# Attention parts added to the residual rows by an accumulating DMA on the GpSimd queue, with the staging buffer removed

A Trainium2 kernel in raw Bass, reviewed for correctness before it was run.

## The reference

~~~python
import numpy as np
import jax
import jax.numpy as jnp
def _softmax(x, axis=-1):
    return jax.nn.softmax(x, axis=axis)
def _gelu(x):
    return jax.nn.gelu(x, approximate=True)
def _silu(x):
    return jax.nn.silu(x)
def _sigmoid(x):
    return jax.nn.sigmoid(x)
def _layernorm(x, axis=-1, eps=1e-05):
    m = jnp.mean(x, axis=axis, keepdims=True)
    v = jnp.var(x, axis=axis, keepdims=True)
    return (x - m) / jnp.sqrt(v + eps)
def _scatter_add(tgt, idx, src, axis=0):
    return tgt.at[idx].add(src)
def _segment_sum(src, seg, n):
    return jax.ops.segment_sum(src, seg, n)
kernel_name = 'mk_xattn_ffn_d1_seqx_r2_340537'
def setup_inputs(seed: int=0):
    np.random.seed(seed)
    _w = jnp.asarray
    def _rec_inputs():
        import jax
        import jax.numpy as jnp
        _rk = jax.random.key(seed)
        x = -0.000125 + 0.9999 * jax.random.normal(jax.random.fold_in(_rk, 1), (8, 512, 2048), jnp.float32)
        _lenS = 512 - jax.random.randint(jax.random.fold_in(_rk, 7), (8,), 0, max(1, 512 // 4) + 1, jnp.int32)
        _lenS2 = 512 - jax.random.randint(jax.random.fold_in(_rk, 8), (8,), 0, max(1, 512 // 4) + 1, jnp.int32)
        _ctx_4096P = jax.random.normal(jax.random.fold_in(_rk, 11), (8, 16, 2048), jnp.float32)
        _ctx_4096c = jax.random.dirichlet(jax.random.fold_in(_rk, 511), 0.3 * jnp.ones((16,), jnp.float32), (8, 512))
        _ctx_4096t = jnp.einsum('bsk,bkd->bsd', _ctx_4096c, _ctx_4096P)
        _ctx_4096t = _ctx_4096t * jax.lax.rsqrt(jnp.mean(jnp.square(_ctx_4096t)) + 1e-12) * 0.953939
        ctx_4096 = -1.52775e-05 + 0.999936 * (_ctx_4096t + 0.3 * jax.random.normal(jax.random.fold_in(_rk, 611), (8, 512, 2048), jnp.float32))
        return (x, ctx_4096)
    x, ctx_4096 = _rec_inputs()
    def _L0_xattn_setup():
        import jax, jax.numpy as jnp
        import numpy as np
        H = 8
        C = 2
        def _autocorrelation(Q, K, V):
            B, L, D = Q.shape
            d = D // H
            q = Q.reshape(B, L, H, d).transpose(0, 2, 1, 3)
            k = K.reshape(B, L, H, d).transpose(0, 2, 1, 3)
            v = V.reshape(B, L, H, d).transpose(0, 2, 1, 3)
            qf = jnp.fft.fft(q, axis=2)
            kf = jnp.fft.fft(k, axis=2)
            corr = jnp.fft.ifft(qf * jnp.conj(kf), axis=2).real
            topk = int(C * np.log(L))
            w, idx = jax.lax.top_k(corr.transpose(0, 1, 3, 2), topk)
            w = jax.nn.softmax(w, axis=-1)
            pos = jnp.arange(L)[:, None]
            out = jnp.zeros_like(v)
            for i in range(topk):
                g = jnp.minimum(idx[:, :, None, :, i] + pos, L - 1)
                out = out + w[:, :, None, :, i] * jnp.take_along_axis(v, g, axis=2)
            return out.transpose(0, 2, 1, 3).reshape(B, L, D)
        key = jax.random.key(seed)
        k1, k2, k3 = jax.random.split(key, 3)
        B, L, D = (16, 256, 2048)
        Q = jax.random.normal(k1, (B, L, D), dtype=jnp.float32)
        K = jax.random.normal(k2, (B, L, D), dtype=jnp.float32)
        V = jax.random.normal(k3, (B, L, D), dtype=jnp.float32)
        return {'Q': Q, 'K': K, 'V': V}
    _L0_xattn_all = _L0_xattn_setup()
    _L0_xattn_in = {k: v for k, v in _L0_xattn_all.items() if k in ()}
    del _L0_xattn_all
    def _L0_ffn_setup():
        import jax, jax.numpy as jnp
        import numpy as np
        key = jax.random.key(seed)
        k = jax.random.split(key, 6)
        x = jax.random.normal(k[0], (4, 1024, 2048), jnp.float32)
        W = jax.random.normal(k[1], (2048, 2048), jnp.float32) * 0.02
        bias = jax.random.normal(k[2], (2048,), jnp.float32) * 0.02
        A = jax.random.normal(k[3], (16, 16, 2048), jnp.float32) * 0.02
        Bf = jax.random.normal(k[4], (16, 2048, 16), jnp.float32) * 0.02
        coeffs = jax.random.uniform(k[5], (16,), jnp.float32)
        scales = jnp.full((16,), 0.5, jnp.float32)
        return {'x': x, 'W': W, 'bias': bias, 'A': A, 'Bf': Bf, 'coeffs': coeffs, 'scales': scales}
    _L0_ffn_all = _L0_ffn_setup()
    _L0_ffn_in = {k: v for k, v in _L0_ffn_all.items() if k in ('W', 'bias', 'A', 'Bf', 'coeffs', 'scales')}
    del _L0_ffn_all
    return {'x': x, 'ctx_4096': ctx_4096, 'L0_ffn_W': _L0_ffn_in['W'], 'L0_ffn_bias': _L0_ffn_in['bias'], 'L0_ffn_A': _L0_ffn_in['A'], 'L0_ffn_Bf': _L0_ffn_in['Bf'], 'L0_ffn_coeffs': _L0_ffn_in['coeffs'], 'L0_ffn_scales': _L0_ffn_in['scales']}
def reference(x, ctx_4096, L0_ffn_W, L0_ffn_bias, L0_ffn_A, L0_ffn_Bf, L0_ffn_coeffs, L0_ffn_scales):
    import jax
    import jax.numpy as jnp
    def _L0_xattn_ref(Q, K, V):
        import jax, jax.numpy as jnp
        import numpy as np
        H = 8
        C = 2
        def _autocorrelation(Q, K, V):
            B, L, D = Q.shape
            d = D // H
            q = Q.reshape(B, L, H, d).transpose(0, 2, 1, 3)
            k = K.reshape(B, L, H, d).transpose(0, 2, 1, 3)
            v = V.reshape(B, L, H, d).transpose(0, 2, 1, 3)
            qf = jnp.fft.fft(q, axis=2)
            kf = jnp.fft.fft(k, axis=2)
            corr = jnp.fft.ifft(qf * jnp.conj(kf), axis=2).real
            topk = int(C * np.log(L))
            w, idx = jax.lax.top_k(corr.transpose(0, 1, 3, 2), topk)
            w = jax.nn.softmax(w, axis=-1)
            pos = jnp.arange(L)[:, None]
            out = jnp.zeros_like(v)
            for i in range(topk):
                g = jnp.minimum(idx[:, :, None, :, i] + pos, L - 1)
                out = out + w[:, :, None, :, i] * jnp.take_along_axis(v, g, axis=2)
            return out.transpose(0, 2, 1, 3).reshape(B, L, D)
        return _autocorrelation(Q, K, V)
    def _L0_ffn_ref(x, W, bias, A, Bf, coeffs, scales):
        import jax, jax.numpy as jnp
        import numpy as np
        out = jnp.einsum('bsd,od->bso', x, W) + bias
        xa = jnp.einsum('bsd,erd->ebsr', x, A)
        w = coeffs * scales
        upd = jnp.einsum('ebsr,eor,e->bso', xa, Bf, w)
        return out + upd
    x = x + _L0_xattn_ref(_layernorm(x, axis=-1), ctx_4096, ctx_4096)
    x = x + _L0_ffn_ref(_layernorm(x, axis=-1), L0_ffn_W, L0_ffn_bias, L0_ffn_A, L0_ffn_Bf, L0_ffn_coeffs, L0_ffn_scales)
    return x
_drawn_inputs = setup_inputs
def setup_inputs(seed=0):
    import zlib
    import numpy as np
    out = dict(_drawn_inputs(seed))
    spreads = {'L0_ffn_scales': (0.5, 0.6)}
    factors = {'L0_ffn_bias': 4.778, 'L0_ffn_coeffs': 2.712}
    for name, (base, spread) in spreads.items():
        noise = np.random.default_rng([zlib.crc32(name.encode()), seed]).standard_normal(out[name].shape)
        drawn = base * np.exp(spread * noise) if base else spread * noise
        out[name] = jnp.asarray(drawn.astype(out[name].dtype))
    for name, factor in factors.items():
        out[name] = (out[name] * factor).astype(out[name].dtype)
    return out
~~~

## The kernel before

This version passed the check below.

Parts that the change does not touch are left out, as marked.

~~~python
from contextlib import ExitStack
import numpy as np
import concourse.bass as bass
from concourse import mybir
F32 = mybir.dt.float32
F16 = mybir.dt.float16
I32 = mybir.dt.int32
ALU = mybir.AluOpType
ACT = mybir.ActivationFunctionType
AX = mybir.AxisListType
T = 128
BATCH, L, D = 8, 512, 2048
TB = L // T
WC = 512
CH = 256
CHUNKS = D // CH
N = BATCH * CHUNKS
SUB = CH // T
XB, VB, LB = 3, 2, 5
LAG, KQ, WR = 14, 4, 3
UNFOLD_FROM = 8
PW, PREPARED = 4, 8
TOPK = int(2 * np.log(L))
KEPT2 = TOPK - 8
NEG = -3.0e38
EPS = 1e-5
ROWS = BATCH * L
TILES = ROWS // T
OT = D // T
DB = D // T
EXPERTS, RANK = 16, 16
ER = EXPERTS * RANK // T
W_SCALE = 2.0 ** 14
H_SCALE = 2.0 ** 10
LAG_SCALE = 2.0 ** 12
EXP_BITS = 0x7F800000
INV_BITS = 0x7F000000
ROOT_BITS = 0x5F3759DF
LINKS, TILE_LINKS, ROOT_LINKS = 12, 9, 14
# ... lines 40 to 120 left out
class Shared:
    def __init__(self, nc, ctx, x, values, consts):
        sb = lambda name, shape, dt=F32: ctx.enter_context(nc.sbuf_tensor(name, shape, dt))
        sem = lambda name: ctx.enter_context(nc.semaphore(name))
# ... lines 125 to 150 left out
def columns_of(n):
    return slice((n % CHUNKS) * CH, (n % CHUNKS + 1) * CH)
def chunk_of(dram, n):
    return dram[n // CHUNKS, :, columns_of(n)].rearrange("(k p) d -> p k d", p=T)
def parts_of(dram, n):
    return dram[n // CHUNKS, :, :, columns_of(n)].rearrange("k p d -> p k d")
def last_row_of(dram, n):
    return dram[n // CHUNKS, 3 * T, columns_of(n)]
def flow(nc, shared, x, W, A, Bf, coeffs, scales, parts, x1s, hrow, bias, whi, wlo, wscale, out):
    x_rows = x.rearrange("b l d -> (b l) d")
    stat, fold, lag_mat, inv, outm = shared.stat, shared.fold, shared.lags, shared.inv, shared.outm
    xs, vs, last = shared.xs, shared.vs, shared.last
    part_rows = parts.rearrange("b k p d -> (b k p) d")
    windows = CHUNKS * (BATCH - 1) + LAG + CHUNKS
    with ExitStack() as ctx:
        sb = lambda name, shape, dt=F32: ctx.enter_context(nc.sbuf_tensor(name, shape, dt))
        sem = lambda name: ctx.enter_context(nc.semaphore(name))
        mix = sb("p_mix", [T, ER])
        mix2 = sb("p_mix2", [T, ER])
        sums_w = [sb(f"p_sums{i}", [T, 1]) for i in range(2)]
        floor2 = sb("p_floor2", [T, 1])
        inverse2 = sb("p_inverse2", [T, 1])
        up = [sb(f"p_up{i}", [T, 1]) for i in range(2)]
        down = sb("p_down", [T, OT])
        x_mv = sb("p_mv", [T, TB, 2])
        with ExitStack() as early:
            pre = lambda name, shape, dt=F32: early.enter_context(nc.sbuf_tensor(name, shape, dt))
            a_sb = pre("p_a", [T, ER, D])
            bt_sb = pre("p_bt", [T, ER, D])
            w_sb = pre("p_w", [T, PW, D])
            p_hi = [pre(f"p_hi{i}", [T, D], F16) for i in range(2)]
            p_lo = [pre(f"p_lo{i}", [T, D], F16) for i in range(2)]
            p_hi_t = [pre(f"p_hi_t{i}", [T, DB, T], F16) for i in range(2)]
            p_lo_t = pre("p_lo_t", [T, DB, T], F16)
        b_in_sb = w_sb[:, 2:4, :].rearrange("p a d -> p (a d)").rearrange("p (e i r) -> p e i r", e=EXPERTS, i=OT)
        attn = sb("f_attn", [T, D])
        row_hi = sb("f_rowhi", [T, D], F16)
        row_lo = sb("f_rowlo", [T, D], F16)
        w_hi = [sb(f"f_whi{i}", [T, TB, KQ, T], F16) for i in range(WR)]
        w_lo = [sb(f"f_wlo{i}", [T, TB, KQ, T], F16) for i in range(WR)]
        h_hi = [sb(f"f_hhi{i}", [T, KQ, L], F16) for i in range(4)]
        h_lo = [sb(f"f_hlo{i}", [T, KQ, L], F16) for i in range(4)]
        y = sb("f_y", [T, TB, WC])
        x1p = sb("f_x1p", [T, TB, WC])
        scale_sb = sb("f_scale", [T, WC])
        bias_sb = sb("f_bias", [T, WC])
        f_bn = sb("f_bn", [T, 4, 6])
        f_mv = sb("f_mv", [T, 2])
        f_veps, f_root, f_sq, f_gain, f_shift = (
            sb(f"f_{name}", [T, 1]) for name in ("veps", "root", "sq", "gain", "shift"))
        rows = [sb(f"a_rows{i}", [T, D]) for i in range(2)]
        row_sums, minus_mean, squares = (sb(f"a_{name}", [T, 2 * TB]) for name in ("row_sums", "minus_mean", "squares"))
        root = sb("a_root", [T, TB])
        s_veps, s_root, s_sq, eps4, three_halves = (
# ... lines 205 to 207 left out
        idle = sb("a_idle", [1, 8])
        tq = sb("a_tq", [T, TB, CH])
        tv = sb("a_tv", [T, TB, CH])
        vu = [sb(f"a_vu{i}", [T, 2, 6, CH]) for i in range(2)]
        vk = [vu[i][:, 0, :, :] for i in range(2)]
        uk = [vu[i][:, 1, :, :] for i in range(2)]
        prod = sb("a_prod", [T, 4, CH])
        zu = sb("a_zu", [T, 4, CH])
        zvf = sb("a_zvf", [T, 2, 4, CH])
        zv, zf = zvf[:, 0, :, :], zvf[:, 1, :, :]
        tu = sb("a_tu", [T, 4, CH])
        twf = sb("a_twf", [T, 2, 4, CH])
        tw, tf = twf[:, 0, :, :], twf[:, 1, :, :]
        term = tf
# ... lines 222 to 225 left out
        b_sb = [zu[:, :, :], zv[:, :, :], zf[:, :, :], tu[:, :, :]]
        so = sb("a_so", [T, TB, CH])
        ident = so[:, 0, 0:T]
        twice = sb("a_twice", [T, CH])
        skew = side
        x_bn = [side[:, 0, 24 * i:24 * (i + 1)].rearrange("p (a s) -> p a s", s=6) for i in range(TB)]
# ... lines 232 to 236 left out
        ps = ctx.enter_context(nc.psum_tensor("a_ps", [T, 4, 2, CH], F32))
        f_ps = ctx.enter_context(nc.psum_tensor("f_ps", [T, TB, WC], F32))
# ... lines 239 to 290 left out
        f_raised = sem("a_f_raised")
        parts_out = sem("a_parts_out")
        rows_in = [sem(f"a_rows_in{i}") for i in range(2)]
        rows_summed = sem("a_rows_summed")
# ... lines 295 to 306 left out
        b_weighted = sem("p_b_weighted")
        delta_mm = sem("p_delta_mm")
        pw_added = sem("p_w_added")
        pw_link = sem("p_link")
        pw_scale_known = sem("p_w_scale_known")
        pw_scaled = sem("p_w_scaled")
        p_hi_done = sem("p_hi_done")
        p_lo_done = sem("p_lo_done")
        pw_summed = sem("p_w_summed")
        p_hi_turned = sem("p_hi_turned")
        p_lo_turned = sem("p_lo_turned")
        p_hi_out = sem("p_hi_out")
        p_lo_out = sem("p_lo_out")
        scale_out = sem("p_scale_out")
        x_bn_done = sem("p_bn_done")
        x_mv_done = sem("p_mv_done")
        x_var_done = sem("p_var_done")
        x_link = sem("p_x_link")
        w_in = [sem(f"f_w_in{i}") for i in range(WR)]
        w_read = sem("f_w_read")
        h_in = [sem(f"f_h_in{i}") for i in range(4)]
        h_out = sem("f_h_out")
        x1_out = sem("f_x1_out")
        attn_in = sem("f_attn_in")
        row_added = sem("f_row_added")
        bn_done = sem("f_bn_done")
        mv_done = sem("f_mv_done")
        f_var_done = sem("f_var_done")
        f_link = sem("f_link")
        f_gain_done = sem("f_gain_done")
        f_shift_done = sem("f_shift_done")
        h_done = sem("f_h_done")
        hi_done = sem("f_hi_done")
        hi_copied = sem("f_hi_copied")
        lo_done = sem("f_lo_done")
        product_mm = sem("f_product_mm")
        y_done = sem("f_y_done")
        y_added = sem("f_y_added")
        x1p_in = sem("f_x1p_in")
        scale_in = sem("f_scale_in")
        bias_in = sem("f_bias_in")
        bias_added = sem("f_bias_added")
        out_out = sem("f_out_out")
        block = ctx.enter_context(nc.Block())
        def stats_tile(w):
            if 1 <= w <= 4:
                return w - 1
            if w >= 5 and (w - 5) % CHUNKS < 4 and (w - 5) // CHUNKS < BATCH - 2:
                return TB * ((w - 5) // CHUNKS + 1) + (w - 5) % CHUNKS
            return None
        def rows_job(w):
            return sum(stats_tile(i) is not None or row_tile(i) is not None for i in range(w % 2, w + 1, 2))
        def row_tile(w):
            if w >= 9 and (w - 9) % CHUNKS < 4 and (w - 9) // CHUNKS < BATCH:
                return TB * ((w - 9) // CHUNKS) + (w - 9) % CHUNKS
            return None
        def product_window(w):
            b, i = divmod(w - LAG, CHUNKS)
            return (b, i) if 0 <= b < BATCH else None
        def folded_once(n):
            return UNFOLD_FROM <= n < LAG
        def turned_by_dma(n):
            at = product_window(n)
            return n < N and at is not None
        def halved_odd(n):
            return turned_by_dma(n)
# ... lines 373 to 376 left out
        def finished_group(w):
            at = product_window(w - 1)
            return 4 * at[0] + at[1] // 2 if at and at[1] % 2 else None
        @block.sync
        def _(sp):
            def load_x(n):
                if n < N:
                    at_least(sp, q_mm, 2 * (n - XB + 1))
                    shared.load_x(sp, n)
            def load_v(n):
                if n >= N:
                    return
                at_least(sp, v_mm, 2 * (n - VB + 1))
                at_least(sp, z_added, n - LB + 1)
                shared.load_v(sp, n)
            def load_rows(w):
                m, r = stats_tile(w), row_tile(w)
                if m is None and r is None:
                    return
                at_least(sp, rows_done, sum(stats_tile(i) is not None for i in range(w - 1)))
                at_least(sp, lo_done, sum(row_tile(i) is not None for i in range(w - 1)))
                at_least(sp, pw_summed, 2 * min(w - 2, PREPARED))
                source = r if m is None else m + TB
                sp.dma_start(rows[w % 2][:, :], x_rows[source * T:(source + 1) * T, :]).then_inc(rows_in[w % 2], 16)
            def load_attn(r, early):
                if r >= TILES:
                    return
                at_least(sp, row_added, r)
                if r == 0 and early:
                    sp.wait_ge(delta_mm, TB * OT)
                cols = slice(0, D) if r % TB else slice(0, D - CH) if early else slice(D - CH, D)
                sp.wait_ge(parts_out, 16 * (CHUNKS * (r // TB + 1) - (r % TB == 0 and early)))
                sp.dma_start(attn[:, cols], part_rows[r * T:(r + 1) * T, cols]).then_inc(attn_in, 16)
            def store_parts(n):
                sp.wait_ge(out_moved, n + 1)
                sp.dma_start(parts_of(parts, n), so[:, :, :]).then_inc(parts_out, 16)
            def turn_weights(n):
                at_least(sp, w0_mm, 2 * n)
                for part, written in enumerate((scaled, w_low)):
                    sp.wait_ge(written, SUB * (n + 1))
                    sp.dma_start_transpose(w_lag[:, part, :, :], w_row[:, part, :, :].rearrange("p g l -> p (g l)")
                                           ).then_inc(w_dma, 16)
            def store_x1(w, r):
                sp.wait_ge(row_added, r + 1)
                sp.dma_start(x1s[r * T:(r + 1) * T, :], rows[w % 2][:, :]).then_inc(x1_out, 16)
            def store_h(r):
                sp.wait_ge(hi_done, r + 1)
                sp.dma_start(hrow[0, r * T:(r + 1) * T, :], row_hi[:, :]).then_inc(h_out, 16)
                sp.wait_ge(lo_done, r + 1)
                sp.dma_start(hrow[1, r * T:(r + 1) * T, :], row_lo[:, :]).then_inc(h_out, 16)
            def unit_read(u):
                g, q = u // 4, u % 4
                if u < 0:
                    return
                if q == 3:
                    sp.wait_ge(product_mm, TB * (g + 1))
                else:
                    sp.wait_ge(w_read, 3 * g + q + 1)
            def load_weights(u):
                if u >= 16 * BATCH:
                    return
                unit_read(u - WR)
# ... lines 439 to 442 left out
            def load_h(b, q):
                if b >= BATCH:
                    return
                unit_read(16 * (b - 1) + 12 + q)
                sp.wait_ge(h_out, 32 * TB * (b + 1))
                cols = slice(q * KQ * T, (q + 1) * KQ * T)
                for dst, part in ((h_hi, 0), (h_lo, 1)):
                    sp.dma_start_transpose(dst[q][:, :, :], hrow[part, b * L:(b + 1) * L, cols]).then_inc(h_in[q], 16)
            def load_group(g):
                if g >= 4 * BATCH:
                    return
                b, cols = g // 4, slice(g % 4 * WC, (g % 4 + 1) * WC)
                at_least(sp, y_done, TB * g)
                sp.dma_start(scale_sb[:, :], wscale[cols].partition_broadcast(T)).then_inc(scale_in, 16)
                at_least(sp, bias_added, g)
                sp.dma_start(bias_sb[:, :], bias[cols].partition_broadcast(T)).then_inc(bias_in, 16)
                at_least(sp, out_out, 16 * g)
                sp.wait_ge(x1_out, 16 * TB * (b + 1))
                sp.dma_start(x1p[:, :, :], x1s[b * L:(b + 1) * L, cols].rearrange("(i p) d -> p i d", p=T)
                             ).then_inc(x1p_in, 16)
            def store_group(g):
                b, cols = g // 4, slice(g % 4 * WC, (g % 4 + 1) * WC)
                if g == 4 * BATCH - 1:
                    for t in range(TB):
                        sp.wait_ge(y_added, TB * g + t + 1)
                        sp.dma_start(out[b, t * T:(t + 1) * T, cols], x1p[:, t, :]).then_inc(out_out, 16)
                    return
                sp.wait_ge(y_added, TB * (g + 1))
                sp.dma_start(out[b, :, cols].rearrange("(i p) d -> p i d", p=T), x1p[:, :, :]).then_inc(out_out, 16)
            def load_tile(n):
                if n >= OT:
# ... lines 474 to 499 left out
            def load_first_rows(k, dst):
                sp.dma_start(dst, x_rows[k * T:(k + 1) * T, :]).then_inc(px_in[k], 16)
            load_first_rows(0, rows[0][:, :])
            load_first_rows(1, rows[1][:, :])
            load_first_rows(2, w_sb[:, 0, :])
            load_first_rows(3, w_sb[:, 1, :])
# ... lines 506 to 511 left out
            shared.load_x(sp, 1)
            sp.dma_start(b_in_sb, Bf.rearrange("e (p i) r -> p e (i r)", i=OT)).then_inc(b_in, 16)
            per = EXPERTS // ER
            for h in range(ER):
                for vec, dst in ((coeffs, mix), (scales, mix2)):
                    part = vec[h * per:(h + 1) * per].unsqueeze(1).broadcast_to([per, RANK])
                    sp.dma_start(dst[:, h:h + 1], part.unsqueeze(2)).then_inc(mix_in, 16)
            load_x(2)
            sp.dma_start(a_sb[:, :, :], A.rearrange("(h e) r d -> (e r) h d", h=ER)).then_inc(a_in, 16)
            for n in range(2):
                load_tile(n)
            load_rows(1)
            load_v(2)
            for n in range(2, PW):
                load_tile(n)
            for w in range(windows + 1):
                r, g, at = row_tile(w), finished_group(w), product_window(w)
                made = 1 < w <= PREPARED + 1
                unit = 2 * (w - LAG)
                if 0 < w <= PREPARED:
                    load_rows(w + 1)
                load_x(w + 3)
                if r is not None and r % TB == 0:
                    load_attn(r, False)
                if made:
                    turn_high(2 * w - 4)
                if at:
                    load_weights(unit + 2)
                if at and at[1] == 0 and at[0] > 0:
                    for q in range(2, 4):
                        load_h(at[0], q)
                if g is not None:
                    store_group(g)
                    load_group(g + 1)
                if row_tile(w - 1) is not None:
                    store_h(row_tile(w - 1))
                if w > PREPARED:
                    load_rows(w + 1)
                if at and at[1] == 7:
                    for q in range(2):
                        load_h(at[0] + 1, q)
                if r is not None:
                    store_x1(w, r)
                    if r % TB < TB - 1:
                        load_attn(r + 1, True)
                if made:
                    store_high(2 * w - 4)
                    turn_low(2 * w - 4)
                    load_tile(2 * w - 4 + PW)
                    turn_high(2 * w - 3)
                    store_low(2 * w - 4)
                if w == LAG - 1:
                    sp.wait_ge(p_hi_out, 16 * OT)
                    sp.wait_ge(p_lo_out, 16 * OT)
                    sp.wait_ge(scale_out, 16 * OT)
                    load_weights(0)
                    load_weights(1)
                    load_group(0)
                if turned_by_dma(w):
                    turn_weights(w)
                if at:
                    load_weights(unit + 3)
                load_v(w + 3)
                if w == LAG - 1:
                    for q in range(4):
                        load_h(0, q)
                if made:
                    store_high(2 * w - 3)
                if 1 < w <= PREPARED:
                    turn_low(2 * w - 3)
                    load_tile(2 * w - 3 + PW)
                    store_low(2 * w - 3)
                if w == PREPARED + 2:
                    turn_low(OT - 1)
                    store_low(OT - 1)
                if PREPARED + 1 <= w < PREPARED + 1 + TB:
                    for n in range(TB * (w - PREPARED - 1), TB * (w - PREPARED)):
                        sp.dma_start(wscale[n * T:(n + 1) * T].unsqueeze(1), down[:, n:n + 1]).then_inc(scale_out, 16)
                if 1 <= w <= N:
                    store_parts(w - 1)
                if w >= CHUNKS and w % CHUNKS == 0 and w // CHUNKS <= BATCH:
                    load_attn(TB * (w // CHUNKS - 1), True)
            sp.wait_ge(out_out, 16 * (4 * BATCH - 1 + TB))
        @block.tensor
        def _(pe):
            def fold_matmul(pair, j, k, source):
                return nc.tensor.matmul(ps[:, pair, j, :], fold[:, k, :], source, start=True, stop=True)
            def fold_two(pair, j, terms):
                for i, (k, source) in enumerate(terms):
                    mm = nc.tensor.matmul(ps[:, pair, j, :], fold[:, k, :], source, start=(i == 0), stop=(i == 1))
                return mm
            def values(n):
                pe.wait_ge(v_folded, n + 1)
                at_least(pe, w0_used, 2 * (n - 1))
                if folded_once(n):
                    fold_two(2, 0, ((0, tv[:, 0, :]), (0, tv[:, 1, :])))
                    fold_two(2, 1, ((2, tv[:, 2, :]), (4, tv[:, 3, :]))).then_inc(v_mm, 1)
                    fold_two(3, 0, ((1, tv[:, 2, :]), (1, tv[:, 3, :])))
                    fold_two(3, 1, ((3, tv[:, 0, :]), (5, tv[:, 1, :]))).then_inc(v_mm, 1)
                    return
# ... lines 612 to 623 left out
            def queries(n):
                pe.wait_ge(q_folded, n + 1)
                q = xs[n % XB]
                if n < 2:
                    pe.wait_ge(u_moved, n + 1)
                else:
                    pe.wait_ge(out_moved, n - 1)
                fold_matmul(2, 0, 0, q[:, 0, :])
# ... lines 632 to 636 left out
            def lags(pair, h, mm_done):
                sums, differences = 2 * h, 2 * h + 1
                for k in range(2):
                    for cls in range(2):
                        main = sums if cls == k else differences
                        out = ps[:, pair + k, cls, :]
                        extra = cls == 0
# ... lines 644 to 736 left out
            def delta(n, j):
                at_least(pe, pw_added, TB * (n - 1) + j + 1)
                for h in range(ER):
                    mm = nc.tensor.matmul(f_ps[:, j, :], bt_sb[:, h, n * T:(n + 1) * T],
                                          a_sb[:, h, j * WC:(j + 1) * WC], start=(h == 0), stop=(h == ER - 1))
                mm.then_inc(delta_mm, 1)
            def fill(w, at, i):
                if i < 3 and 1 <= w <= PREPARED:
# ... lines 745 to 791 left out
        def _(act):
# ... lines 793 to 887 left out
            def row_high(w, r):
                act.wait_ge(h_done, r + 1)
                at_least(act, h_out, 32 * r)
                copy(row_hi[:, :], rows[w % 2][:, :]).then_inc(hi_done, 1)
                if r < TB:
                    act.wait_ge(hi_done, r + 1)
# ... lines 894 to 964 left out
        def _(pool):
# ... lines 966 to 969 left out
            def fold_values(n):
                if n >= N:
                    return
                v = vs[n % VB]
                pool.wait_ge(shared.v_in[n % VB], 16 * (n // VB + 1))
                at_least(pool, u_mm, 2 * n)
                by_half = pairs(v[:, :, :])
                nc.gpsimd.tensor_tensor(tv[:, 0:2, :], by_half[:, 0], by_half[:, 1], ALU.add).then_inc(v_paired, 1)
                pool.wait_ge(v_paired, n + 1)
                pool.wait_ge(doubled, n + 1)
                add(tv[:, 0:2, :], twice[:, :].unsqueeze(1).broadcast_to([T, 2, CH]), ALU.subtract
                    ).then_inc(v_lowered, 1)
                pool.wait_ge(v_lowered, n + 1)
                halved = nc.gpsimd.tensor_tensor(tv[:, 2:4, :], by_half[:, 0], by_half[:, 1], ALU.subtract)
                if folded_once(n):
                    halved.then_inc(v_folded, 1)
                    return
                halved.then_inc(v_halved, 1)
                pool.wait_ge(v_halved, n + 1 - sum(folded_once(i) for i in range(n)))
                by_half = pairs(tv[:, :, :])
                nc.gpsimd.tensor_tensor(v[:, 0:2, :], by_half[:, 0], by_half[:, 1], ALU.add)
                nc.gpsimd.tensor_tensor(v[:, 2:4, :], by_half[:, 0], by_half[:, 1], ALU.subtract
                                        ).then_inc(v_folded, 1)
            def fold_queries(n):
                if n >= N:
                    return
                q = xs[n % XB]
                pool.wait_ge(q_normed, n + 1)
                at_least(pool, q_folded, n)
                nc.gpsimd.tensor_tensor(tq[:, 0:2, :], q[:, 0:2, :], q[:, 2:4, :], ALU.add)
                nc.gpsimd.tensor_tensor(tq[:, 2:4, :], q[:, 0:2, :], q[:, 2:4, :], ALU.subtract
                                        ).then_inc(q_halved, 1)
                pool.wait_ge(q_halved, n + 1)
                by_half = pairs(tq[:, :, :])
                nc.gpsimd.tensor_tensor(q[:, 0:2, :], by_half[:, 0], by_half[:, 1], ALU.add)
                nc.gpsimd.tensor_tensor(q[:, 2:4, :], by_half[:, 0], by_half[:, 1], ALU.subtract
                                        ).then_inc(q_folded, 1)
            def add_products(n):
                pool.wait_ge(q_used, 2 * (n + 1))
                add(prod[:, 0:2, :], term[:, 0:2, :], ALU.add).then_inc(prod_added, 1)
                nc.gpsimd.tensor_tensor(prod[:, 2:4, :], term[:, 2:4, :], prod[:, 2:4, :], ALU.subtract
                                        ).then_inc(prod_added, 1)
            def add_upper(n):
                pool.wait_ge(w1_used, 2 * (n + 1))
                add(zu[:, 2:4, :], tu[:, 2:4, :], ALU.subtract)
                pool.wait_ge(u_raised, n + 1)
                add(zu[:, 0:2, :], tu[:, 0:2, :], ALU.add).then_inc(zu_added, 1)
            def add_lower(n):
                pool.wait_ge(w0_used, 2 * (n + 1))
                add(zv[:, 0:2, :], tw[:, 0:2, :], ALU.add)
                add(zv[:, 2:4, :], tw[:, 2:4, :], ALU.subtract).then_inc(z_paired, 1)
                add(zf[:, 2:4, :], tf[:, 2:4, :], ALU.subtract)
                pool.wait_ge(f_raised, n + 1)
                add(zf[:, 0:2, :], tf[:, 0:2, :], ALU.add)
                pool.wait_ge(z_paired, n + 1)
                pool.wait_ge(zu_added, n + 1)
                add(zu[:, 0:2, :], zv[:, 0:2, :], ALU.add)
                add(zu[:, 2:4, :], zv[:, 2:4, :], ALU.add).then_inc(z_added, 1)
            def add_row(w, r):
                pool.wait_ge(rows_in[w % 2], 16 * rows_job(w))
                pool.wait_ge(attn_in, 16 * (r + r // TB + 2))
                add(rows[w % 2][:, :], attn[:, :], ALU.add).then_inc(row_added, 1)
            def add_bias(g):
                pool.wait_ge(x1p_in, 16 * (g + 1))
                pool.wait_ge(bias_in, 16 * (g + 1))
                add(x1p[:, :, :], bias_sb[:, :].unsqueeze(1).broadcast_to([T, TB, WC]), ALU.add
                    ).then_inc(bias_added, 1)
            def add_group(g):
                pool.wait_ge(bias_added, g + 1)
                for t in range(TB):
                    pool.wait_ge(y_done, TB * g + t + 1)
                    add(x1p[:, t, :], y[:, t, :], ALU.add).then_inc(y_added, 1)
            nc.gpsimd.memset(rows_but_0[:, :], 1.0).then_inc(mask_set, 1)
            pool.wait_ge(mask_set, 1)
            nc.gpsimd.memset(rows_but_0[0:1, :], 0.0).then_inc(mask_set, 1)
            def tile_low(n):
                pool.wait_ge(p_hi_done, n + 1)
                at_least(pool, p_lo_turned, 16 * (n - 1))
                nc.gpsimd.tensor_tensor(p_lo[n % 2][:, :], w_sb[:, n % PW, :], p_hi[n % 2][:, :], ALU.subtract
                                        ).then_inc(p_lo_done, 1)
            fold_values(0)
# ... lines 1051 to 1054 left out
            for w in range(windows + 1):
                r, g, at = row_tile(w), finished_group(w), product_window(w)
                if 0 < w < N:
                    add_products(w)
                if g is not None:
                    add_group(g)
                if 1 <= w <= N:
                    add_upper(w - 1)
                if 1 <= w <= N:
                    add_lower(w - 1)
                if r is not None:
                    add_row(w, r)
                if w == PREPARED + 2:
                    tile_low(OT - 1)
                if 1 < w <= PREPARED + 1:
                    tile_low(2 * w - 4)
                fold_queries(w + 2)
                fold_values(w + 2)
                if 1 < w <= PREPARED:
                    tile_low(2 * w - 3)
                if at and at[1] % 2 == 1:
                    add_bias(4 * at[0] + at[1] // 2)
        @block.vector
        def _(dve):
            def product(out, a, b):
                return nc.vector.tensor_tensor(out, a, b, ALU.mult)
            def twice_over(spectrum):
                return spectrum.rearrange("p j c -> p (j c)").unsqueeze(1).broadcast_to([T, 2, 2 * CH])
            def paired(blocks):
                return blocks.rearrange("p (a j) c -> p a (j c)", a=2)
# ... lines 1085 to 1171 left out
            def close_statistics(w):
                m = stats_tile(w - 1)
                if m is None or m % TB < TB - 1:
                    return
                of = m // TB + 1
                gain, columns = stat[:, of % 2, :, :], slice((m - TB + 1) % (2 * TB), m % (2 * TB) + 1)
                dve.wait_ge(rows_done, m + 1)
                dve.wait_ge(q_normed, CHUNKS * (of - 1))
                link, base = root_link, ROOT_LINKS * (of - 1)
                nc.vector.scalar_tensor_tensor(out=s_veps[:, :], in0=squares[:, columns], scalar=1.0 / D, in1=eps4[:, :],
# ... lines 1182 to 1185 left out
                for i in range(3):
# ... lines 1187 to 1190 left out
                    nc.vector.tensor_tensor(s_sq[:, :], s_sq[:, :], s_root[:, :], ALU.mult).then_inc(link, 1)
                    dve.wait_ge(link, at + 4)
                    nc.vector.scalar_tensor_tensor(out=s_sq[:, :], in0=s_sq[:, :], scalar=-0.5, in1=three_halves[:, :],
                                                   op0=ALU.mult, op1=ALU.add).then_inc(link, 1)
                    dve.wait_ge(link, at + 5)
                    nc.vector.tensor_tensor(gain[:, 0, :] if i == 2 else s_root[:, :], s_root[:, :], s_sq[:, :], ALU.mult
                                            ).then_inc(link, 1)
                dve.wait_ge(link, base + ROOT_LINKS)
                nc.vector.tensor_tensor(gain[:, 1, :], minus_mean[:, columns], gain[:, 0, :], ALU.mult
                                        ).then_inc(stat_done, 1)
            def part_output(n):
                dve.wait_ge(out_copied, n + 1)
                at_least(dve, parts_out, 16 * n)
                by_sign = so[:, :, :].rearrange("p (j s) c -> p s j c", s=2)
                even, odd = ps[:, 2:4, 0, :], skew[:, :, :]
                nc.vector.tensor_tensor(by_sign[:, 0], even, odd, ALU.add)
                nc.vector.tensor_tensor(by_sign[:, 1], even, odd, ALU.subtract).then_inc(out_moved, 1)
            def row_statistics(w, r):
                dve.wait_ge(row_added, r + 1)
                for j in range(4):
                    op = nc.vector.bn_stats(f_bn[:, j, :], rows[w % 2][:, j * WC:(j + 1) * WC])
                op.then_inc(bn_done, 1)
                wait_apart(nc, dve, bn_done, r + 1, idle[:, 6:7])
                nc.vector.bn_aggr(f_mv[:, :], f_bn[:, :, :].rearrange("p a s -> p (a s)")).then_inc(mv_done, 1)
                dve.wait_ge(mv_done, r + 1)
                nc.vector.tensor_scalar(f_veps[:, :], f_mv[:, 1:2], EPS, None, ALU.add).then_inc(f_var_done, 1)
            def row_gain(r):
                dve.wait_ge(f_var_done, r + 1)
                inverse_root_of_tile(nc, dve, f_veps[:, :], f_root[:, :], f_sq[:, :], f_gain[:, :], H_SCALE, f_link,
                                     TILE_LINKS * r).then_inc(f_gain_done, 1)
                dve.wait_ge(f_gain_done, r + 1)
                nc.vector.tensor_scalar(f_shift[:, :], f_mv[:, 0:1], f_gain[:, 0:1], -1.0, ALU.mult, ALU.mult
                                        ).then_inc(f_shift_done, 1)
            def row_low(w, r):
                dve.wait_ge(hi_done, r + 1)
                at_least(dve, h_out, 32 * r)
                high = row_hi[:, :]
                if r < TB:
                    dve.wait_ge(hi_copied, r + 1)
                    high = f_ps[:, :, :].rearrange("p a c -> p (a c)")
                nc.vector.tensor_tensor(row_lo[:, :], rows[w % 2][:, :], high, ALU.subtract).then_inc(lo_done, 1)
            def scale_group(g):
                dve.wait_ge(scale_in, 16 * (g + 1))
# ... lines 1234 to 1256 left out
            def weigh(h):
                dve.wait_ge(b_turned, h + 1)
                by_row = bt_sb[:, h, :].rearrange("e (p i) -> e i p", i=OT)
                nc.vector.tensor_scalar(by_row, f_ps[:, :, :].rearrange("p a (i o) -> p (a i) o", o=T), mix[:, h:h + 1],
                                        None, ALU.mult).then_inc(b_weighted, 1)
            def tile_add(n, j):
                if j == 0:
                    dve.wait_ge(pw_in[n % PW], 16 * (n // PW + 1))
                dve.wait_ge(delta_mm, TB * n + j + 1)
                part = w_sb[:, n % PW, j * WC:(j + 1) * WC]
                nc.vector.tensor_tensor(part, part, f_ps[:, j, :], ALU.add).then_inc(pw_added, 1)
# ... lines 1268 to 1335 left out
def program(nc, x, values, W, bias, A, Bf, coeffs, scales, consts, out):
    parts = nc.dram_tensor("parts_scratch", [BATCH, 4, T, D], F32, kind="Internal").ap()
    x1s = nc.dram_tensor("x1_scratch", [ROWS, D], F32, kind="Internal").ap()
    hrow = nc.dram_tensor("h_scratch", [2, ROWS, D], F16, kind="Internal").ap()
    whi = nc.dram_tensor("whi_scratch", [T, D // WC, DB // KQ, TB, KQ, T], F16, kind="Internal").ap()
    wlo = nc.dram_tensor("wlo_scratch", [T, D // WC, DB // KQ, TB, KQ, T], F16, kind="Internal").ap()
    wscale = nc.dram_tensor("wscale_scratch", [D], F32, kind="Internal").ap()
# ... lines 1343 to 1345 left out
_INS = ["x", "ctx_4096", "L0_ffn_W", "L0_ffn_bias", "L0_ffn_A", "L0_ffn_Bf", "L0_ffn_coeffs", "L0_ffn_scales"]
def kernel(**inputs):
# ... lines 1348 to 1351 left out
    for name in _INS:
# ... lines 1353 to 1357 left out
        args.append(nc.dram_tensor(f"in_{name}_dram", a.shape, mybir.dt.from_np(a.dtype), kind="ExternalInput").ap())
    for name, a in transform_matrices().items():
        a = np.ascontiguousarray(a if a.dtype == np.float16 else a.astype(np.float32))
        arrays[f"const_{name}_dram"] = a
        consts[name] = nc.dram_tensor(f"const_{name}_dram", a.shape, mybir.dt.from_np(a.dtype), kind="ExternalInput").ap()
    out = nc.dram_tensor("out_0_dram", (BATCH, L, D), F32, kind="ExternalOutput").ap()
# ... lines 1364 to 1367 left out
~~~

## The change

The residual add used to load a tile of attention output from `part_rows` into `attn`, after which GpSimd added it to `rows[w % 2]`. Now GpSimd issues one DMA with `accum_op=ALU.add` that reads `part_rows` from DRAM and accumulates straight into the row tile. This drops an 8 KiB buffer, its semaphore, the split early and late loads on the sync queue, and a 2048-column elementwise add on GpSimd. `row_added` now counts 16 per row, and its waits are rescaled to match.

~~~diff
--- before.py
+++ after.py
@@ -182,9 +182,8 @@
             p_lo = [pre(f"p_lo{i}", [T, D], F16) for i in range(2)]
             p_hi_t = [pre(f"p_hi_t{i}", [T, DB, T], F16) for i in range(2)]
             p_lo_t = pre("p_lo_t", [T, DB, T], F16)
         b_in_sb = w_sb[:, 2:4, :].rearrange("p a d -> p (a d)").rearrange("p (e i r) -> p e i r", e=EXPERTS, i=OT)
-        attn = sb("f_attn", [T, D])
         row_hi = sb("f_rowhi", [T, D], F16)
         row_lo = sb("f_rowlo", [T, D], F16)
         w_hi = [sb(f"f_whi{i}", [T, TB, KQ, T], F16) for i in range(WR)]
         w_lo = [sb(f"f_wlo{i}", [T, TB, KQ, T], F16) for i in range(WR)]
@@ -326,9 +325,8 @@
         w_read = sem("f_w_read")
         h_in = [sem(f"f_h_in{i}") for i in range(4)]
         h_out = sem("f_h_out")
         x1_out = sem("f_x1_out")
-        attn_in = sem("f_attn_in")
         row_added = sem("f_row_added")
         bn_done = sem("f_bn_done")
         mv_done = sem("f_mv_done")
         f_var_done = sem("f_var_done")
@@ -397,17 +395,8 @@
                 at_least(sp, lo_done, sum(row_tile(i) is not None for i in range(w - 1)))
                 at_least(sp, pw_summed, 2 * min(w - 2, PREPARED))
                 source = r if m is None else m + TB
                 sp.dma_start(rows[w % 2][:, :], x_rows[source * T:(source + 1) * T, :]).then_inc(rows_in[w % 2], 16)
-            def load_attn(r, early):
-                if r >= TILES:
-                    return
-                at_least(sp, row_added, r)
-                if r == 0 and early:
-                    sp.wait_ge(delta_mm, TB * OT)
-                cols = slice(0, D) if r % TB else slice(0, D - CH) if early else slice(D - CH, D)
-                sp.wait_ge(parts_out, 16 * (CHUNKS * (r // TB + 1) - (r % TB == 0 and early)))
-                sp.dma_start(attn[:, cols], part_rows[r * T:(r + 1) * T, cols]).then_inc(attn_in, 16)
             def store_parts(n):
                 sp.wait_ge(out_moved, n + 1)
                 sp.dma_start(parts_of(parts, n), so[:, :, :]).then_inc(parts_out, 16)
             def turn_weights(n):
@@ -416,9 +405,9 @@
                     sp.wait_ge(written, SUB * (n + 1))
                     sp.dma_start_transpose(w_lag[:, part, :, :], w_row[:, part, :, :].rearrange("p g l -> p (g l)")
                                            ).then_inc(w_dma, 16)
             def store_x1(w, r):
-                sp.wait_ge(row_added, r + 1)
+                sp.wait_ge(row_added, 16 * (r + 1))
                 sp.dma_start(x1s[r * T:(r + 1) * T, :], rows[w % 2][:, :]).then_inc(x1_out, 16)
             def store_h(r):
                 sp.wait_ge(hi_done, r + 1)
                 sp.dma_start(hrow[0, r * T:(r + 1) * T, :], row_hi[:, :]).then_inc(h_out, 16)
@@ -530,10 +519,8 @@
                 unit = 2 * (w - LAG)
                 if 0 < w <= PREPARED:
                     load_rows(w + 1)
                 load_x(w + 3)
-                if r is not None and r % TB == 0:
-                    load_attn(r, False)
                 if made:
                     turn_high(2 * w - 4)
                 if at:
                     load_weights(unit + 2)
@@ -551,10 +538,8 @@
                     for q in range(2):
                         load_h(at[0] + 1, q)
                 if r is not None:
                     store_x1(w, r)
-                    if r % TB < TB - 1:
-                        load_attn(r + 1, True)
                 if made:
                     store_high(2 * w - 4)
                     turn_low(2 * w - 4)
                     load_tile(2 * w - 4 + PW)
@@ -588,10 +573,8 @@
                     for n in range(TB * (w - PREPARED - 1), TB * (w - PREPARED)):
                         sp.dma_start(wscale[n * T:(n + 1) * T].unsqueeze(1), down[:, n:n + 1]).then_inc(scale_out, 16)
                 if 1 <= w <= N:
                     store_parts(w - 1)
-                if w >= CHUNKS and w % CHUNKS == 0 and w // CHUNKS <= BATCH:
-                    load_attn(TB * (w // CHUNKS - 1), True)
             sp.wait_ge(out_out, 16 * (4 * BATCH - 1 + TB))
         @block.tensor
         def _(pe):
             def fold_matmul(pair, j, k, source):
@@ -1026,10 +1009,11 @@
                 add(zu[:, 0:2, :], zv[:, 0:2, :], ALU.add)
                 add(zu[:, 2:4, :], zv[:, 2:4, :], ALU.add).then_inc(z_added, 1)
             def add_row(w, r):
                 pool.wait_ge(rows_in[w % 2], 16 * rows_job(w))
-                pool.wait_ge(attn_in, 16 * (r + r // TB + 2))
-                add(rows[w % 2][:, :], attn[:, :], ALU.add).then_inc(row_added, 1)
+                pool.wait_ge(parts_out, 16 * CHUNKS * (r // TB + 1))
+                nc.gpsimd.dma_start(rows[w % 2][:, :], part_rows[r * T:(r + 1) * T, :], accum_op=ALU.add
+                                    ).then_inc(row_added, 16)
             def add_bias(g):
                 pool.wait_ge(x1p_in, 16 * (g + 1))
                 pool.wait_ge(bias_in, 16 * (g + 1))
                 add(x1p[:, :, :], bias_sb[:, :].unsqueeze(1).broadcast_to([T, TB, WC]), ALU.add
@@ -1205,9 +1189,9 @@
                 even, odd = ps[:, 2:4, 0, :], skew[:, :, :]
                 nc.vector.tensor_tensor(by_sign[:, 0], even, odd, ALU.add)
                 nc.vector.tensor_tensor(by_sign[:, 1], even, odd, ALU.subtract).then_inc(out_moved, 1)
             def row_statistics(w, r):
-                dve.wait_ge(row_added, r + 1)
+                dve.wait_ge(row_added, 16 * (r + 1))
                 for j in range(4):
                     op = nc.vector.bn_stats(f_bn[:, j, :], rows[w % 2][:, j * WC:(j + 1) * WC])
                 op.then_inc(bn_done, 1)
                 wait_apart(nc, dve, bn_done, r + 1, idle[:, 6:7])
~~~

## The check

The check is the build for the chip, then a run in the instruction-level simulator with its race detector on. The run must end, and the outputs must be finite and agree with the reference within bounds. The ways it can end:

A. it passes
B. a data race: two accesses to the same memory (SBUF, PSUM or DRAM) that nothing orders, a PSUM bank conflict among them
C. a semaphore race: a wait that different increments can meet, or an increment or clear that is not ordered with a wait and can change what the wait sees
D. deadlock or hang: instructions wait on each other for ever, whether the build finds the cycle, the simulator stops, or the run times out
E. NaN or inf turns up in an output or on the way
F. wrong values: finite, but they differ from the reference by more than the check allows
G. a read of memory that was never written or still holds another tile's data, or an access out of bounds
H. the build refuses the kernel: no space, an operand or instruction that the hardware rules do not allow, or a check of the builder such as low-precision accumulation
I. the chip stops the program with an error

## The review, before the run

**Source order.** `add_row` waits `parts_out` for `16 * CHUNKS * (r // TB + 1)`, which is all eight chunks of the batch. `part_output(n)` waits `parts_out` for 16·n, so only one parts store is in flight and the count is unambiguous. Safe.

**Destination order.** `rows_in[w % 2]` is awaited before the accumulate is issued. Reload of the same buffer waits `lo_done`, which follows `row_added` through the statistics. Safe.

**Counts.** The visible waits, in `store_x1` and `row_statistics`, both became `16 * (r + 1)`. No visible wait still names `attn_in`.

**Legality.** The Trainium skill (DMA: Bandwidth & Descriptors) ties accumulate to the GpSimd queue, which is used here. Both sides are fp32 [128, 2048], so there is no cast.

**Two accumulates in flight.** Pool no longer finishes the add in program order. At w = 66 and 67 (r = 29 and 30), `load_rows(67)` precedes `store_x1(66, 29)` on SP. `add_products` and `finished_group(67)` put no wait in front of the second accumulate. Increments from r = 30 could then help meet the wait for r = 29. In earlier windows, Pool's wait on `q_used` probably orders them through DVE. This is a real but late suspicion.

**SBUF layout.** This place deserves the least trust. The `early` stack is closed before `attn` and its successors are allocated, so those successors reuse its bytes while the early tensors are still live. The old guard `sp.wait_ge(delta_mm, TB * OT)` before the first `attn` load confirms the overlay.

Per partition, the early tensors in KiB from the region's start are:
- `a_sb` 0–16, `bt_sb` 16–32, `w_sb` 32–64
- `p_hi` 64–72, `p_lo` 72–80
- `p_hi_t[0]` 80–84, `p_hi_t[1]` 84–88, `p_lo_t` 88–92

The old successors were `attn` 8, `row_hi` and `row_lo` 8, `w_hi` and `w_lo` 24, `h_hi` and `h_lo` 32, `y` 8, `x1p` 8, scale and bias 4. They total exactly 92, so `f_bn` and `rows` began just past the early region.

Without `attn` the successors total 84. `f_bn`, `f_mv` and the [T, 1] scalars now start at 84, and `rows[0]` covers about 84.3–92.3. It lies over `p_hi_t[1]` and `p_lo_t`.

`rows` is used throughout weight preparation. In SP's w = 3, `load_rows(4)` fills `rows[0]` with stats tile 3, which is consumed in window 4. Later in the same trip, `turn_low(2)`, `turn_high(3)` and `turn_low(3)` transpose weights into `p_lo_t` and `p_hi_t[1]`.

`load_rows` waits on `rows_done`, `lo_done` and `pw_summed`. None of these orders a row load against the stores out of `p_lo_t`. The transposes were written for buffers disjoint from `rows`, and no visible wait orders them after the row's consumer. Sharing the SP queue does not help: the same skill page says that two DMAs on one queue are not ordered and only the completion semaphore counts.

The same happens at w = 9 and 10. `row_statistics` writes `f_bn` while tile 15 passes through `p_hi_t[1]`, and `turn_low(15)` writes under the row of r = 1.

If the detector missed it, batch statistics and low weight parts would be corrupted and the values wrong.

**Other overlays after the shift.** `row_hi` and `row_lo` stay inside `a_sb`. Their first write follows `row_statistics(9, 0)`, which on DVE should come after the last `tile_add`. `w_*`, `h_*`, `x1p`, scale and bias load at w = 13, behind the waits on `p_hi_out`, `p_lo_out` and `scale_out`. These look safe.

**Numerics.** One fp32 add as before.

A 0.05, B 0.74, C 0.10, D 0.01, E 0.01, F 0.05, G 0.01, H 0.03, I 0.00

Forecast: B

## The result

The version failed with a data race.

~~~text
RaceCondition: Single-core race (core 0)
WRITE(p_lo_t) without proper synchronization with prior op WRITE(a_rows0) which is Activation instruction #99, but this WRITE is only synchronized with Activation instructions through #98. The current op is SDMA packets on HWDGE queue of SP (qSPDynamicHW) engines 0,1,2,3,4,5,6,7,8,9,10,11,12,13,14,15 (#42 on engine 0).
Prior Instruction I-14069 : ACT Activation wait:S[p_w_summed]>=2 out=[dt.float32@a_rows0_set:[[2048, 128], [1, 2048]], dt.float32@p_sums0_set:[[1, 128], [1, 1]]] in=[dt.float32@p_w_set+4096:[[8192, 128], [1, 2048]], 0, 1, 0] func=ActivationFunctionType.Abs  update:S[p_w_summed]++1
Current Instruction I-110 :  SP DmaTransposeAnt wait:S[p_lo_done]>=1 out=[dt.float16@p_lo_t_set:[[2048, 128], [128, 16], [1, 128]]] in=[dt.float16@p_lo0_set:[[2048, 128], [1, 2048]]] tile_src_rows=16 tile_src_cols=128  update:S[p_lo_turned]+=16
~~~

## The repair

A later version passed the same check. Against the failing version:

~~~diff
--- before.py
+++ after.py
@@ -177,18 +177,19 @@
             pre = lambda name, shape, dt=F32: early.enter_context(nc.sbuf_tensor(name, shape, dt))
             a_sb = pre("p_a", [T, ER, D])
             bt_sb = pre("p_bt", [T, ER, D])
             w_sb = pre("p_w", [T, PW, D])
             p_hi = [pre(f"p_hi{i}", [T, D], F16) for i in range(2)]
             p_lo = [pre(f"p_lo{i}", [T, D], F16) for i in range(2)]
             p_hi_t = [pre(f"p_hi_t{i}", [T, DB, T], F16) for i in range(2)]
             p_lo_t = pre("p_lo_t", [T, DB, T], F16)
         b_in_sb = w_sb[:, 2:4, :].rearrange("p a d -> p (a d)").rearrange("p (e i r) -> p e i r", e=EXPERTS, i=OT)
+        attn = sb("f_attn", [T, D])
         row_hi = sb("f_rowhi", [T, D], F16)
         row_lo = sb("f_rowlo", [T, D], F16)
         w_hi = [sb(f"f_whi{i}", [T, TB, KQ, T], F16) for i in range(WR)]
         w_lo = [sb(f"f_wlo{i}", [T, TB, KQ, T], F16) for i in range(WR)]
         h_hi = [sb(f"f_hhi{i}", [T, KQ, L], F16) for i in range(4)]
         h_lo = [sb(f"f_hlo{i}", [T, KQ, L], F16) for i in range(4)]
         y = sb("f_y", [T, TB, WC])
         x1p = sb("f_x1p", [T, TB, WC])
         scale_sb = sb("f_scale", [T, WC])
@@ -320,19 +321,19 @@
         x_bn_done = sem("p_bn_done")
         x_mv_done = sem("p_mv_done")
         x_var_done = sem("p_var_done")
         x_link = sem("p_x_link")
         w_in = [sem(f"f_w_in{i}") for i in range(WR)]
         w_read = sem("f_w_read")
         h_in = [sem(f"f_h_in{i}") for i in range(4)]
         h_out = sem("f_h_out")
         x1_out = sem("f_x1_out")
-        row_added = sem("f_row_added")
+        row_added = [sem(f"f_row_added{i}") for i in range(2)]
         bn_done = sem("f_bn_done")
         mv_done = sem("f_mv_done")
         f_var_done = sem("f_var_done")
         f_link = sem("f_link")
         f_gain_done = sem("f_gain_done")
         f_shift_done = sem("f_shift_done")
         h_done = sem("f_h_done")
         hi_done = sem("f_hi_done")
         hi_copied = sem("f_hi_copied")
@@ -400,19 +401,19 @@
                 sp.wait_ge(out_moved, n + 1)
                 sp.dma_start(parts_of(parts, n), so[:, :, :]).then_inc(parts_out, 16)
             def turn_weights(n):
                 at_least(sp, w0_mm, 2 * n)
                 for part, written in enumerate((scaled, w_low)):
                     sp.wait_ge(written, SUB * (n + 1))
                     sp.dma_start_transpose(w_lag[:, part, :, :], w_row[:, part, :, :].rearrange("p g l -> p (g l)")
                                            ).then_inc(w_dma, 16)
             def store_x1(w, r):
-                sp.wait_ge(row_added, 16 * (r + 1))
+                sp.wait_ge(row_added[w % 2], 16 * (r // 2 + 1))
                 sp.dma_start(x1s[r * T:(r + 1) * T, :], rows[w % 2][:, :]).then_inc(x1_out, 16)
             def store_h(r):
                 sp.wait_ge(hi_done, r + 1)
                 sp.dma_start(hrow[0, r * T:(r + 1) * T, :], row_hi[:, :]).then_inc(h_out, 16)
                 sp.wait_ge(lo_done, r + 1)
                 sp.dma_start(hrow[1, r * T:(r + 1) * T, :], row_lo[:, :]).then_inc(h_out, 16)
             def unit_read(u):
                 g, q = u // 4, u % 4
                 if u < 0:
@@ -1006,19 +1007,19 @@
                 add(zf[:, 0:2, :], tf[:, 0:2, :], ALU.add)
                 pool.wait_ge(z_paired, n + 1)
                 pool.wait_ge(zu_added, n + 1)
                 add(zu[:, 0:2, :], zv[:, 0:2, :], ALU.add)
                 add(zu[:, 2:4, :], zv[:, 2:4, :], ALU.add).then_inc(z_added, 1)
             def add_row(w, r):
                 pool.wait_ge(rows_in[w % 2], 16 * rows_job(w))
                 pool.wait_ge(parts_out, 16 * CHUNKS * (r // TB + 1))
                 nc.gpsimd.dma_start(rows[w % 2][:, :], part_rows[r * T:(r + 1) * T, :], accum_op=ALU.add
-                                    ).then_inc(row_added, 16)
+                                    ).then_inc(row_added[w % 2], 16)
             def add_bias(g):
                 pool.wait_ge(x1p_in, 16 * (g + 1))
                 pool.wait_ge(bias_in, 16 * (g + 1))
                 add(x1p[:, :, :], bias_sb[:, :].unsqueeze(1).broadcast_to([T, TB, WC]), ALU.add
                     ).then_inc(bias_added, 1)
             def add_group(g):
                 pool.wait_ge(bias_added, g + 1)
                 for t in range(TB):
                     pool.wait_ge(y_done, TB * g + t + 1)
@@ -1184,19 +1185,19 @@
                                         ).then_inc(stat_done, 1)
             def part_output(n):
                 dve.wait_ge(out_copied, n + 1)
                 at_least(dve, parts_out, 16 * n)
                 by_sign = so[:, :, :].rearrange("p (j s) c -> p s j c", s=2)
                 even, odd = ps[:, 2:4, 0, :], skew[:, :, :]
                 nc.vector.tensor_tensor(by_sign[:, 0], even, odd, ALU.add)
                 nc.vector.tensor_tensor(by_sign[:, 1], even, odd, ALU.subtract).then_inc(out_moved, 1)
             def row_statistics(w, r):
-                dve.wait_ge(row_added, 16 * (r + 1))
+                dve.wait_ge(row_added[w % 2], 16 * (r // 2 + 1))
                 for j in range(4):
                     op = nc.vector.bn_stats(f_bn[:, j, :], rows[w % 2][:, j * WC:(j + 1) * WC])
                 op.then_inc(bn_done, 1)
                 wait_apart(nc, dve, bn_done, r + 1, idle[:, 6:7])
                 nc.vector.bn_aggr(f_mv[:, :], f_bn[:, :, :].rearrange("p a s -> p (a s)")).then_inc(mv_done, 1)
                 dve.wait_ge(mv_done, r + 1)
                 nc.vector.tensor_scalar(f_veps[:, :], f_mv[:, 1:2], EPS, None, ALU.add).then_inc(f_var_done, 1)
             def row_gain(r):
                 dve.wait_ge(f_var_done, r + 1)
~~~

## Which parts matter

Each of these was run through the same check:

- only the part of the repair at lines 186 to 186 (from `row_hi = sb("f_rowhi", [T, D], F16)`) of the failing version: failed with a semaphore race ("SemaphoreRace: Pool (I-20950) increments semaphore 215:f_row_added from 480 to 496 and is not ordered after SP (I-2089)'s wait for it >= 480, which can be met by Pool (I-20947) (incremented it to 480) and also by this update: on hardware the wait may pass after either.")
- the repair without its part at lines 186 to 186 (from `row_hi = sb("f_rowhi", [T, D], F16)`) of the failing version: failed with a data race, as before

## Why

**Two early buffers and a row buffer came to share bytes.** The tensors made through `pre` live in the `early` stack. That stack is closed before `attn` and its successors are allocated, so those successors take the same bytes. The early tensors fill 92 KiB per partition, with `p_hi_t[1]` at 84–88 and `p_lo_t` at 88–92.

In the version before, `attn` through `bias_sb` also added up to 92 KiB, so `f_bn` and `rows` fell just past the early region. The change deletes `attn = sb("f_attn", [T, D])`, which is 8 KiB. Everything after it moves down by 8 KiB, and `rows[0]` lands at about 84.3–92.3, over `p_hi_t[1]` and `p_lo_t`. No line that allocates `rows` or `p_lo_t` was edited.

**The reported pair.** The current instruction waits for `p_lo_done` >= 1 and transposes `p_lo0` into `p_lo_t`. That matches `turn_low(0)`, which SP reaches in trip w = 2 through `turn_low(2 * w - 4)`.

The prior instruction is an ACT `Abs`. It reads a slot of `p_w`, writes its elementwise result to `a_rows0` and its sum to `p_sums0`, and waits for `p_w_summed` >= 2. It is the third weight sum and appears to use `rows[0]` as scratch.

In the same SP trip, `load_rows(3)` waits `pw_summed` for `2 * min(1, 8)` = 2. That wait covers the first two sums and not the third; the message puts SP's synchronisation one ACT instruction short of it, at #98. Nothing orders the third sum against the transpose. Before the change they touched different bytes and needed no order.

**The repair.** The restored line `attn = sb("f_attn", [T, D])` removes this fault. No printed line of the repair uses `attn` again. It is padding that pushes `rows` back past `p_lo_t`. It cures the overlap rather than hiding it, at the price of the 8 KiB the change had saved. The repair without that line failed with the data race as before, so the `row_added` lines alone do not cure it.

**A second fault stood behind the first.** With only the `attn` line restored, the run failed with a semaphore race on `f_row_added`, from 480 to 496. The value 480 is 16 · 30, the wait for r = 29, and 496 is reached by r = 30.

These rows belong to w = 66 and 67. SP issues `load_rows(67)` before `store_x1(66, 29)`. On Pool nothing in front of the accumulate for r = 30 waits for r = 29 to land: `add_products`, `add_upper` and `add_lower` have stopped, and `finished_group(67)` is None. Before the change the add ran on Pool itself and raised the semaphore by 1. As a DMA it is only issued there.

The repair gives each row buffer its own semaphore and counts `16 * (r // 2 + 1)`. For r = 29 that is 240 on `row_added[0]`. The next increment there is r = 31, whose row load `load_rows(68)` comes after `store_x1(66, 29)` on SP. That load also waits for `lo_done` of r = 29, which follows DVE's wait.

**Not settled.** The runs do not show whether the overlaps with `p_hi_t[1]` and with `f_bn` would also have been reported. The ACT code for the sum is not printed, so its trip is not counted here. Allocating `rows` and the `f_bn` group explicitly outside the overlaid region is not run.

## On a chip

Harm is possible on a chip: if the ACT scratch result lands in `p_lo_t` between the transpose and its store, the low part of a weight tile goes out wrong. This rests on the overlapping allocations in the code and on the Trainium skill's architecture page, which calls unsynchronised access to the same memory by independent engines a real hazard. No chip run is shown.

## The review in hindsight

The forecast was right. The deciding step was adding up both sides of the overlay to 92 KiB and seeing that removing `attn` puts `rows[0]` over `p_hi_t[1]` and `p_lo_t`.

The colliding pair differs from the one reported. The review began at "In SP's w = 3, `load_rows(4)` fills `rows[0]`" and took a row load as the other party. The tool stopped earlier, at `turn_low(0)` in w = 2, against an ACT scratch write into `rows[0]`. That ACT code is left out. The visible wait `at_least(sp, pw_summed, 2 * min(w - 2, PREPARED))` in `load_rows` did hint that the weight sums use `rows`. The review listed this wait without asking why a row load should need it.

The semaphore suspicion at r = 29 and 30 was exact. The run with only the `attn` line failed on that wait for 480. The review ranked it second, which is the order in which the faults appeared.

## What to carry to other kernels

When a buffer is removed from a region that overlays earlier tensors, recompute the offset of every later allocation and see which earlier tensors each one now lies over; the colliding tensors may not appear in the diff at all. When a compute instruction becomes a DMA, check every wait on its semaphore for a second DMA that can be in flight on it. The Trainium skill's DMA page advises one semaphore per in-flight slot, and the passing version gives each row buffer its own. A first reported fault can hide a second, so keep working through the remaining suspicions after the first is found.
